# A change to a kernel

A Trainium2 kernel in raw Bass. Each change is traced through the code before it is run; then its result is given, and at the end why.

## The inputs

The reference program's inputs, by name, type and shape:

~~~text
x: float32 [16, 512, 512]
adj: float32 [16, 512, 512]
L0_gnn_router_w: float32 [512, 4]
L0_gnn_router_b: float32 [4]
L0_gnn_expert_w: float32 [4, 512, 512]
L0_gnn_bn_gamma: float32 [4, 512]
L0_gnn_bn_beta: float32 [4, 512]
L1_gnn_Wq: float32 [512, 512]
L1_gnn_Wk: float32 [512, 512]
L1_gnn_Wv: float32 [512, 512]
L1_gnn_Wo: float32 [512, 512]
~~~

## The kernel

This version passes the check below. Parts that the changes do not touch are left out, as marked.

~~~python
from contextlib import ExitStack
import concourse.bass as bass
from concourse import mybir
P = 128
ALU = mybir.AluOpType
ACT = mybir.ActivationFunctionType
AX = mybir.AxisListType
F32 = mybir.dt.float32
F32R = mybir.dt.float32r
U32 = mybir.dt.uint32
B, N, H = 16, 512, 512
NT = N // P
E = 4
HEADS, HD = 16, 32
G = HEADS // NT
J = 4
STEPS = G * NT
EPS = 1e-5
LOWEST = -3.0e38
QSCALE = float(H) ** -0.5 / 2.0
PARTS = ((0, 0), (0, 1), (1, 0))
SLOTS = ([("k", 2, 0)]
         + [("o", 0, -1), ("o", 1, -1), ("o", 2, -1), ("q", 2, 0), ("o", 3, -1), ("k", 3, 0), ("q", 3, 0)]
         + [("v", 0, 1), ("v", 1, 1), ("v", 2, 1), ("k", 0, 1), ("q", 0, 1), ("v", 3, 1), ("k", 1, 1), ("q", 1, 1)])
AHEAD = STEPS // 2
O_STEPS = {s: i for s, (kind, i, _) in enumerate(SLOTS) if kind == "o"}
O_ADDED = {s + 1: i for s, i in O_STEPS.items()}
O_NORMED = {s + 2: i for s, i in O_STEPS.items()}
X_LOADS = {2: 0, 4: 1, 5: 2, 6: 3}
Y_STEPS = {5: 0, 6: 1, 7: 2, 8: 3}
RELU_STEPS = {1: (0,), 2: (1, 2), 3: (3,)}
Y_NORMED = {s + 1: i for s, i in Y_STEPS.items()}
XT_EARLY, XT_MIDDLE = {8: 0, 9: 1}, {9: 2, 10: 3}
OT_STEPS = {0: 3, 6: 0, 8: 1, 12: 2}
ACT_COPIES_3 = (3, 4, 5, 6)
def copies_act(b, s, n=0):
    return (3 * STEPS + len(ACT_COPIES_3)) * b + 3 * s + sum(x < s for x in ACT_COPIES_3) + n
def copies_dve(b, s):
    return (STEPS - len(ACT_COPIES_3)) * b + s - sum(x < s for x in ACT_COPIES_3)
def x1_tile(b, t):
    return (NT * (2 * b - 2) + t) % (NT + 1)
def residual_tile(b, t):
    return (NT * (2 * b + 1) + t) % (NT + 1)
def need(eng, sem, count):
    if not isinstance(count, int) or count > 0:
        eng.wait_ge(sem, count)
def f32(ap):
    return ap.bitcast(F32)
def gnn_program(nc, x, adj, adj_t, router_wt, router_b, expert_w, bn_gamma, bn_beta, WqT, WkT, WvT, WoT, out):
    outT_dram = nc.dram_tensor("outT_spill", [B, H, N], F32).ap()
    x1_dram = nc.dram_tensor("x1_spill", [B, N, H], F32).ap()
    def rows(dram, b):
        return dram[bass.ds(b, 1)].rearrange("o (t p) n -> p (o t) n", p=P)
    def row_tile(dram, b, t):
        return dram[bass.ds(b, 1), t * P:(t + 1) * P, :].rearrange("o p n -> p (o n)")
    with ExitStack() as ctx:
        sems = {}
        def sem(name):
            sems[name] = ctx.enter_context(nc.semaphore(name))
            return sems[name]
        def sb(stack, name, shape, dt=F32):
            return stack.enter_context(nc.sbuf_tensor(name, shape, dt))
        bank = [ctx.enter_context(nc.psum_tensor(f"bank{i}", [P, 512], F32)) for i in range(8)]
        ident = sb(ctx, "ident", [P, P])
# ... lines 65 to 67 left out
        wT = {m: [sb(ctx, f"w{m}T{p}", [P, NT, H], F32R) for p in range(2)] for m in "kqvo"}
# ... lines 69 to 109 left out
            prob = sb(l1, "prob", [P, 2, J, N])
            probT = sb(l1, "probT", [P, J, NT, 2 * P])
            adj_sb = sb(l1, "adj_sb", [P, NT, N])
            z = sb(l1, "z", [P, NT + 1, H])
            stage = {m: [sb(l1, f"stage_{m}{p}", [P, N], F32R) for p in range(2)] for m in "kq"}
# ... lines 115 to 175 left out
        xT_lo = sem("xT_lo")
        dense_ps = {m: sem(f"dense_ps_{m}") for m in "kqvo"}
        stage_hi = {m: sem(f"stage_hi_{m}") for m in "kq"}
        stage_lo = {m: sem(f"stage_lo_{m}") for m in "kq"}
        packed = {m: sem(f"packed_{m}") for m in "kq"}
        v_done = sem("v_done")
        s_ps = sem("s_ps")
        s_max = sem("s_max")
        neg_done = sem("neg_done")
        exp_done = sem("exp_done")
        p_ps = sem("p_ps")
        pT_act = sem("pT_act")
        pT_dve = sem("pT_dve")
# ... lines 189 to 194 left out
        r_sb = sem("r_sb")
        o_norm = sem("o_norm")
        oT_hi = sem("oT_hi")
        oT_lo = sem("oT_lo")
# ... lines 199 to 208 left out
        s_bank = (bank[0], bank[1], bank[2], bank[0])
        dense_bank = (bank[3], bank[7])
        t_bank, pv_bank = bank[4:6], bank[6]
        def by_block(ps):
            return ps[:, :].rearrange("p (h n) -> p h n", n=P)
        first_y_bank = (bank[3], bank[0], bank[1], bank[2])
        first_xT_bank = (bank[7], bank[4], bank[5], bank[6])
        last_o_bank = (dense_bank[0], dense_bank[1], s_bank[1], s_bank[2])
        y_bank = {t: dense_bank[(s + 1) % 2] for s, t in Y_STEPS.items()}
        xT_bank = {t: dense_bank[s % 2] for s, t in XT_EARLY.items()}
        xT_bank.update({t: dense_bank[(s + 1) % 2] for s, t in XT_MIDDLE.items()})
        def wait_apart(eng, sem, count):
            if isinstance(count, int):
                need(eng, sem, count)
            else:
                count = eng.to_reg(count)
                eng.wait_ge(ident_zero, 1)
                eng.wait_ge(sem, count)
        def layer0_over(eng):
            eng.wait_ge(outT_ps, NT * B)
            eng.wait_ge(outT_sb, NT * B)
            eng.wait_ge(outT_kept, B)
            eng.wait_ge(outT_spilled, 16 * B)
        def iterations(body):
            for b in range(B):
                body(b, b % 2, b == 0, b == B - 1)
        def is_live(slot, first, last):
            rel = SLOTS[slot][2]
            return not (rel < 0 and first) and not (rel > 0 and last)
        block = ctx.enter_context(nc.Block())
        @block.sync
        def _(sp):
            def load0(b):
                wait_apart(sp, x_lo, b)
                wait_apart(sp, x_added, 3 * b)
                sp.dma_start(x_raw[:, :, :], rows(x, b)).then_inc(x_in, 16)
                wait_apart(sp, adjT_lo, b)
                sp.dma_start(adj_raw[:, :, :], rows(adj_t, b)).then_inc(adj_in, 16)
            def spill_outT(b):
                wait_apart(sp, outT_sb, NT * b + NT)
                sp.dma_start(rows(outT_dram, b), outT[:, :, :]).then_inc(outT_spilled, 16)
# ... lines 250 to 265 left out
            def load_adj(b, t, reused):
                if reused:
                    wait_apart(sp, s_max, 64 * (b - 1) + J * (12 + t) + J)
                sp.dma_start(adj_sb[:, t, :], row_tile(adj, b, t)).then_inc(adj1_in[t], 16)
            def load_yT(b, par):
                wait_apart(sp, pv_ps, 8 * (b - 1))
                sp.dma_start(v[:, par, :, :], rows(outT_dram, b)).then_inc(yT_in, 16)
            def pack(m, b, g):
                ring = g % 2
                wait_apart(sp, s_ps, 64 * b + 16 * (g - 1))
                dst = kp if m == "k" else qp
                for half, split in ((0, stage_hi[m]), (1, stage_lo[m])):
                    wait_apart(sp, split, NT * b + g + 1)
                    for part in ((half, half + 2) if m == "k" else (2 * half, 2 * half + 1)):
                        sp.dma_start(f32(dst[part * HD:(part + 1) * HD, ring, :, :]).rearrange("p j n -> p (j n)"),
                                     f32(stage[m][half][:, :])).then_inc(packed[m], 16)
            def spill_x1(b):
                wait_apart(sp, x1_done, NT * b + NT)
                for t in range(NT):
                    sp.dma_start(row_tile(x1_dram, b, t), z[:, x1_tile(b, t), :]).then_inc(x1_spilled, 16)
            def load_x1(b, last):
                sp.wait_ge(x1_spilled, 64 * (b + 1 if last else b + 2))
                sp.wait_ge(xT_ps, NT * (b + 1 if last else b + 2))
                for t in range(NT):
                    if t == 0 or last:
                        need(sp, out_stored[NT - 1 if t == 0 else t - 1], 16 * b)
                    sp.dma_start(z[:, residual_tile(b, t), :], row_tile(x1_dram, b, t)).then_inc(x1_back, 16)
            layer0_over(sp)
# ... lines 294 to 301 left out
            def batch(b, par, first, last):
                if not last:
                    load_yT(b + 1, 1 - par)
                for s in range(STEPS):
                    kind, i, rel = SLOTS[s]
                    if kind in "kq" and is_live(s, first, last):
                        pack(kind, b + rel, i)
                    if s == 9 and not last:
                        spill_x1(b + 1)
                    if s >= 12 and not last:
                        load_adj(b + 1, s - 12, True)
                    if s == 13:
                        load_x1(b, last)
# ... lines 315 to 318 left out
        def _(pool):
            nc.gpsimd.memset(ident[:, :], 0.0).then_inc(ident_zero, 1)
            pool.wait_ge(ident_zero, 1)
            nc.gpsimd.affine_select(out=ident[:, :], in_=ident[:, :], compare_op=ALU.not_equal, fill=1.0,
                                    base=0, pattern=[[-1, P]], channel_multiplier=1).then_inc(consts_made, 1)
            nc.gpsimd.memset(minus_half[:, :], -0.5).then_inc(consts_made, 1)
# ... lines 325 to 337 left out
            def layer_norm_rstd(which, b, t, mv_sem, eps_sem, rstd_sem):
                wait_apart(pool, mv_sem, NT * b + t + 1)
                nc.gpsimd.tensor_scalar(veps[:, which, t % 2, :], mv_ln[:, which, t % 2, 1:2], EPS, None,
                                        ALU.add).then_inc(eps_sem, 1)
                pool.wait_ge(eps_sem, NT * b + t + 1)
                nc.gpsimd.tensor_tensor(rstd[:, which, t % 2, :], veps[:, which, t % 2, :],
                                        minus_half[:, 0:1], ALU.pow).then_inc(rstd_sem, 1)
            def softmax_weights(b, g):
                ring = g % 2
                n = 3 * (G * b + g)
                wait_apart(pool, exp_done, 64 * b + 16 * g + 16)
                nc.gpsimd.tensor_scalar(is_512[:, :], row_sum[:, ring, :], float(N), None,
                                        ALU.is_equal).then_inc(live_chain, 1)
# ... lines 351 to 362 left out
            def store_out(b, t):
                wait_apart(pool, f_done, NT * b + t + 1)
                pool.dma_start(row_tile(out, b, t), z[:, residual_tile(b, t), :]).then_inc(out_stored[t], 16)
            def load_x(b, t, first):
                if t == 0:
                    pool.wait_ge(x1_spilled, 64 * b)
                    pool.wait_ge(xT_ps, NT * b)
                else:
                    need(pool, out_stored[t - 1], 16 * (b - 1))
                pool.dma_start(z[:, x1_tile(b, t), :], row_tile(x, b, t)).then_inc(x1_x_in[t], 16)
# ... lines 373 to 377 left out
            def batch(b, par, first, last):
                for s in range(STEPS):
                    if s in X_LOADS and not last:
                        load_x(b + 1, X_LOADS[s], first)
                    if s % NT == 3:
                        softmax_weights(b, s // NT)
                    if s in O_ADDED and not first:
                        layer_norm_rstd(1, b - 1, O_ADDED[s], f_mv, f_eps, f_rstd)
                    if s in O_NORMED and not first:
                        store_out(b - 1, O_NORMED[s])
                    if s in Y_STEPS and not last:
                        layer_norm_rstd(0, b + 1, Y_STEPS[s], y_mv, y_eps, y_rstd)
# ... lines 390 to 392 left out
            for t in range(NT):
                store_out(B - 1, t)
        @block.tensor
        def _(pe):
            mm = nc.tensor.matmul
            def z_tiles(b):
                pe.wait_ge(x_lo, b + 1)
                pe.wait_ge(adjT_lo, b + 1)
                for i in range(NT):
                    if i == 1:
                        score_product(b)
                    for mt in range(NT):
                        for n, (a, c) in enumerate(PARTS):
                            ins = mm(z_bank[i][:, :], x_part[a][:, mt, i * P:(i + 1) * P], adjT[c][:, mt, :],
                                     start=(mt == 0 and n == 0), stop=(mt == NT - 1 and n == 2))
                    ins.then_inc(z_ps, 1)
            def out_tile(b, i):
                if i == 0:
                    pe.wait_ge(sel_lo, b + 1)
                if i < 2:
                    need(pe, outT_sb, NT * (b - 1) + 3 + i)
                else:
                    pe.wait_ge(outT_sb, NT * b + i - 1)
                ps = out_bank[i % 2]
                for ht in range(NT):
                    if i == 0:
                        pe.wait_ge(z_lo, NT * b + ht + 1)
                    for n, (a, c) in enumerate(PARTS):
                        ins = mm(ps[:, :], w_sel[a][:, ht, i * P:(i + 1) * P], zT[c][:, ht, :],
                                 start=(ht == 0 and n == 0), stop=(ht == NT - 1 and n == 2))
                ins.then_inc(outT_ps, 1)
            def score_product(b):
                pe.wait_ge(scored, E * b + E)
                need(pe, route, 5 * b)
                mm(score_bank[0:1, 0:E], inv_n[:, :], score_part[:, :], start=True, stop=True).then_inc(score_ps, 1)
            pe.wait_ge(consts_made, 5 + E)
            z_tiles(0)
            def batch0(b):
                for i in range(NT):
                    out_tile(b, i)
                z_tiles(b + 1)
# ... lines 434 to 437 left out
            pe.wait_ge(route, 5 * B)
            nc.tensor.transpose(onehot_bank[:, B * E:B * E + 2 * E * NT], gb_rows[:, :], ident[0:2 * E * NT, 0:2 * E * NT])
            mm(onehot_bank[:, 0:B * E], ones_row[:, :], onehot_row[:, :, :].rearrange("p b e -> p (b e)"),
               start=True, stop=True).then_inc(onehot_ps, 1)
            for i in range(NT):
                out_tile(B - 1, i)
            def y_rows(b, t, ps, par):
                pe.wait_ge(yT_relu, NT * b + NT)
                for kt in range(NT):
                    ins = nc.tensor.transpose(ps[:, kt * P:(kt + 1) * P],
                                              v[:, par, kt, t * P:(t + 1) * P], ident[:, :])
                ins.then_inc(y_ps, 1)
            def x1_transpose(b, t, ps):
                pe.wait_ge(x1_done, NT * b + t + 1)
                for ht in range(NT):
                    ins = nc.tensor.transpose(ps[:, ht * P:(ht + 1) * P],
                                              z[:, x1_tile(b, t), ht * P:(ht + 1) * P], ident[:, :])
                ins.then_inc(xT_ps, 1)
            def dense(kind, b, i, tiles, ps):
                if kind == "o" and i == 0:
                    pe.wait_ge(oT_lo, NT * b + tiles[-1] + 1)
                if kind == "v" and tiles[0] == 0:
                    pe.wait_ge(xT_lo, NT * b + i + 1)
                if kind == "k" and i == 0 and tiles[0] == 0:
                    pe.wait_ge(xT_lo, NT * b + NT)
                for t in tiles:
                    for n, (a, c) in enumerate(PARTS):
                        if kind in "kq":
                            w, m = wT[kind][a][:, t, i * P:(i + 1) * P], xT[c][:, t, :]
                        elif kind == "v":
                            w, m = xT[a][:, t, i * P:(i + 1) * P], wT["v"][c][:, t, :]
                        else:
                            w, m = oT[a][:, t, i * P:(i + 1) * P], wT["o"][c][:, t, :]
                        ins = mm(ps[:, :], w, m, start=(t == 0 and n == 0), stop=(t == NT - 1 and n == 2))
                if tiles[-1] == NT - 1:
                    ins.then_inc(dense_ps[kind], 1)
            def scores(b, s, heads):
                g, t = s // NT, s % NT
                if t == 0 and heads[0] == 0:
                    for m in "kq":
                        pe.wait_ge(packed[m], 64 * (NT * b + g + 1))
                if heads[0] == 0:
                    need(pe, s_max, 64 * b + J * s)
                else:
                    pe.wait_ge(s_max, 64 * b + J * s + 1)
                for j in heads:
                    mm(s_bank[j][:, :], qp[:, g % 2, j, t * P:(t + 1) * P], kp[:, g % 2, j, :],
                       start=True, stop=True).then_inc(s_ps, 1)
            def weigh_v(b, s, par):
                g, t = s // NT, s % NT
                if s == 1:
                    pe.wait_ge(v_done, NT * b + NT)
                if t == 1:
                    need(pe, o_norm, G * b + g)
                pe.wait_ge(pT_act, copies_act(b, s + 1))
                pe.wait_ge(pT_dve, copies_dve(b, s + 1))
                for mt in range(NT):
                    for j in range(J):
                        c = (g * J + j) * HD
                        ins = mm(pv_bank[j * HD:(j + 1) * HD, (t - 1) * P:(t + 1) * P], v[:, par, mt, c:c + HD],
                                 probT[:, j, mt, :], start=(mt == 0), stop=(mt == NT - 1), skip_group_check=True)
                ins.then_inc(pv_ps, 1)
            def spread_recip(b, g):
                pe.wait_ge(wide_done, G * b + g + 1)
                for t in range(NT):
                    ins = nc.tensor.transpose(t_bank[0][:, t * P:(t + 1) * P],
                                              recip_wide[:, J * t:J * t + J, :].rearrange("p a d -> p (a d)"),
                                              ident[:, :])
                ins.then_inc(r_ps, 1)
            def prob_transpose(b, s, j):
                pe.wait_ge(exp_done, 64 * b + J * s + j + 1)
                for mt in range(NT):
                    ins = nc.tensor.transpose(t_bank[j % 2][:, mt * P:(mt + 1) * P],
                                              prob[:, s % 2, j, mt * P:(mt + 1) * P], ident[:, :])
                ins.then_inc(p_ps, 1)
            def t_bank_freed(n, b, s):
                if n == 0 or (s - 1) % STEPS in ACT_COPIES_3:
                    need(pe, pT_act, copies_act(b, s))
                else:
                    need(pe, pT_dve, copies_dve(b, s))
            pe.wait_ge(w_lo, 4)
            for t in range(NT):
                y_rows(0, t, first_y_bank[t], 0)
            pe.wait_ge(outT_sb, NT * B)
            pe.wait_ge(bn_chain, BN_BANK)
            for t in range(2):
                x1_transpose(0, t, first_xT_bank[t])
            for s in range(AHEAD, STEPS):
                kind, i, _ = SLOTS[s]
                if s in (AHEAD + 1, AHEAD + 2):
                    x1_transpose(0, s - AHEAD + 1, first_xT_bank[s - AHEAD + 1])
                if s == AHEAD:
                    pe.wait_ge(y_sum, 1)
                elif s == AHEAD + 1:
                    pe.wait_ge(xT_lo, 1)
                else:
                    pe.wait_ge(freed[SLOTS[s - 2][0]], SLOTS[s - 2][1] + 1)
                dense(kind, 0, i, range(NT), dense_bank[s % 2])
            scores(0, 0, (0, 1, 2))
            scores(0, 0, (3,))
            def batch(b, par, first, last):
                reader = [(freed[SLOTS[s][0]], NT * b + SLOTS[s][1] + 1) for s in (STEPS - 2, STEPS - 1)]
                for s in range(STEPS):
                    kind, i, rel = SLOTS[s]
                    there = is_live(s, first, last)
                    other = (s + 1) % 2
                    group_end = s % NT == 0 and not (first and s == 0)
                    late = s in XT_EARLY
                    def next_scores(heads):
                        if s + 1 < STEPS:
                            scores(b, s + 1, heads)
                        elif not last:
                            scores(b + 1, 0, heads)
                    def dense_half(half):
                        if there:
                            if half == 0:
                                pe.wait_ge(*reader[s % 2])
                            dense(kind, b + rel, i, (2 * half, 2 * half + 1), dense_bank[s % 2])
                    next_scores((0, 1, 2))
                    if s in XT_EARLY and not last:
                        pe.wait_ge(*reader[s % 2])
                        x1_transpose(b + 1, XT_EARLY[s], dense_bank[s % 2])
                        reader[s % 2] = (xT_lo, NT * (b + 1) + XT_EARLY[s] + 1)
                    if not late:
                        dense_half(0)
                    if last and s == STEPS - 1:
                        dense("o", b, 1, range(NT - 1), last_o_bank[1])
                    if group_end:
                        t_bank_freed(0, b, s)
                        spread_recip(b if s else b - 1, s // NT - 1 if s else G - 1)
                    next_scores((3,))
                    if s > 0 and s % 2 == 0:
                        weigh_v(b, s - 1, par)
                    elif s == 0 and not first:
                        weigh_v(b - 1, STEPS - 1, 1 - par)
                    if group_end:
                        pe.wait_ge(r_sb, G * b + s // NT)
                    if not group_end:
                        t_bank_freed(0, b, s)
                    prob_transpose(b, s, 0)
                    t_bank_freed(1, b, s)
                    prob_transpose(b, s, 1)
                    if s in Y_STEPS and not last:
                        pe.wait_ge(*reader[other])
                        y_rows(b + 1, Y_STEPS[s], dense_bank[other], 1 - par)
                        reader[other] = (y_sum, NT * (b + 1) + Y_STEPS[s] + 1)
                    if s in XT_MIDDLE and not last:
                        pe.wait_ge(*reader[other])
                        x1_transpose(b + 1, XT_MIDDLE[s], dense_bank[other])
                        reader[other] = (xT_lo, NT * (b + 1) + XT_MIDDLE[s] + 1)
                    if not late:
                        dense_half(1)
                    if last and s == STEPS - 2:
                        for n in range(2):
                            pe.wait_ge(*reader[n])
                        dense("o", b, 0, range(NT - 1), last_o_bank[0])
                    if last and s == STEPS - 1:
                        pe.wait_ge(s_max, 64 * B)
                        dense("o", b, 2, range(NT - 1), last_o_bank[2])
                    pe.wait_ge(pT_act, copies_act(b, s, 1))
                    prob_transpose(b, s, 2)
                    pe.wait_ge(pT_act, copies_act(b, s, 2))
                    prob_transpose(b, s, 3)
                    if late:
                        dense_half(0)
                        dense_half(1)
                    if there:
                        reader[s % 2] = (freed[kind], NT * (b + rel) + i + 1)
            iterations(batch)
            pe.wait_ge(pT_act, copies_act(B, 0))
            spread_recip(B - 1, G - 1)
            weigh_v(B - 1, STEPS - 1, 1)
            dense("o", B - 1, 3, range(NT - 1), last_o_bank[3])
            for i in range(NT):
                dense("o", B - 1, i, (NT - 1,), last_o_bank[i])
        @block.scalar
        def _(act):
            def copy(dst, src, scale=1.0):
                return nc.scalar.activation(dst, src, ACT.Copy, scale=scale)
            def split_x(b):
                act.wait_ge(x_in, 16 * b + 16)
                need(act, z_ps, NT * b)
                copy(x_part[0][:, :, :], x_raw[:, :, :]).then_inc(x_hi, 1)
            def adjT_high(b):
                act.wait_ge(adj_in, 16 * b + 16)
                need(act, z_ps, NT * b)
                copy(adjT[0][:, :, :], adj_raw[:, :, :]).then_inc(adjT_hi, 1)
            def pick_expert(b):
                wait_apart(act, route, 5 * b + 4)
                no = act.value_load(index8[0:1, 0:1], min_val=0, max_val=E - 1)
                need(act, outT_ps, NT * b)
                copy(w_sel[0][:, :, :],
                     expert[:, bass.ds(no, 1), :, :].rearrange("p o t n -> p (o t) n")).then_inc(sel_hi, 1)
            def z_high(b, t):
                act.wait_ge(z_ps, NT * b + t + 1)
                need(act, outT_ps, NT * b)
                copy(zT[0][:, t, :], z_bank[t][:, :]).then_inc(z_hi, 1)
            def z_and_expert(b):
                z_high(b, 0)
                pick_expert(b)
                for t in range(1, NT):
                    z_high(b, t)
            def copy_outT(b, tiles=range(NT)):
                for t in tiles:
                    act.wait_ge(outT_ps, NT * b + t + 1)
                    if t == 0:
                        need(act, outT_spilled, 16 * b)
                        need(act, outT_st, NT * b)
                    copy(outT[:, t, :], out_bank[t % 2][:, :]).then_inc(outT_sb, 1)
            def weight_high(i):
                act.wait_ge(raw_in, 16 * i + 16)
                m = "kqvo"[i]
                copy(wT[m][0][:, :, :], w_raw[:, :, :], QSCALE if m == "q" else 1.0).then_inc(w_hi, 1)
            split_x(0)
            adjT_high(0)
# ... lines 653 to 658 left out
            def batch0(b):
                split_x(b + 1)
                adjT_high(b + 1)
                copy_outT(b)
                z_and_expert(b + 1)
# ... lines 664 to 671 left out
            def relu_yT(b, t, par):
                if t == 0:
                    act.wait_ge(yT_in, 16 * b + 16)
                nc.scalar.activation(v[:, par, t, :], v[:, par, t, :], ACT.Relu,
                                     bias=bn_bias[:, bass.ds(b, 1), t:t + 1].rearrange("p o c -> p (o c)"),
                                     scale=bn_scale[:, bass.ds(b, 1), t:t + 1].rearrange("p o c -> p (o c)")).then_inc(yT_relu, 1)
            def xT_high(b, t, ps):
                act.wait_ge(xT_ps, NT * b + t + 1)
                need(act, dense_ps["q"], NT * b)
                copy(xT[0][:, :, t * P:(t + 1) * P], by_block(ps)).then_inc(xT_hi, 1)
            def dense_out(s, b, par):
                kind, i, _ = SLOTS[s]
                ps = dense_bank[s % 2]
                act.wait_ge(dense_ps[kind], NT * b + i + 1)
                if kind == "v":
                    if i == 0:
                        act.wait_ge(y_ps, NT * b + NT)
                    copy(v[:, par, i, :], ps[:, :]).then_inc(v_done, 1)
                else:
                    need(act, packed[kind], 64 * (NT * b + i))
                    copy(stage[kind][0][:, :], ps[:, :]).then_inc(stage_hi[kind], 1)
            def exp(b, s, j):
                g, t = s // NT, s % NT
                if j == 0:
                    act.wait_ge(neg_done, 16 * b + s + 1)
                    if t == 0:
                        need(act, wide_done, G * b + g - 1)
                nc.scalar.activation(prob[:, s % 2, j, :], prob[:, s % 2, j, :], ACT.Exp, scale=2.0,
                                     bias=neg_max[:, s % 2, j:j + 1],
                                     accum_out=row_sum[:, g % 2, J * t + j:J * t + j + 1]).then_inc(exp_done, 1)
            def copy_probT(b, s, j):
                act.wait_ge(p_ps, 64 * b + J * s + j + 1)
                copy(probT[:, j, :, s % 2 * P:(s % 2 + 1) * P], by_block(t_bank[j % 2])).then_inc(pT_act, 1)
            def copy_recip(b, g):
                act.wait_ge(r_ps, G * b + g + 1)
                need(act, oT_lo, G * b + g)
                copy(recip[:, :], t_bank[0][:, :]).then_inc(r_sb, 1)
            def oT_high(b, g):
                act.wait_ge(o_norm, G * b + g + 1)
                if g == 0:
                    need(act, dense_ps["o"], NT * b)
                copy(oT[0][:, g, :], recip[:, :]).then_inc(oT_hi, 1)
            act.wait_ge(bn_ready, 1)
            for t in range(NT):
                relu_yT(0, t, 0)
            for t in range(NT):
                xT_high(0, t, first_xT_bank[t])
            for s in range(AHEAD, STEPS):
                dense_out(s, 0, 0)
            for j in range(J):
                exp(0, 0, j)
            def batch(b, par, first, last):
                for s in range(STEPS):
                    nb, ns = (b, s + 1) if s + 1 < STEPS else (b + 1, 0)
                    ahead = not (last and ns == 0)
                    group_end = s % NT == 0 and not (first and s == 0)
                    gb, gg = (b, s // NT - 1) if s > 0 else (b - 1, G - 1)
                    if group_end:
                        copy_recip(gb, gg)
                    if s in XT_EARLY and not last:
                        xT_high(b + 1, XT_EARLY[s], xT_bank[XT_EARLY[s]])
                    copy_probT(b, s, 0)
                    copy_probT(b, s, 1)
                    if s in OT_STEPS and not (first and s == 0):
                        oT_high(b if s else b - 1, OT_STEPS[s])
                    if s in XT_MIDDLE and not last:
                        xT_high(b + 1, XT_MIDDLE[s], xT_bank[XT_MIDDLE[s]])
                    if ahead:
                        exp(nb, ns, 0)
                        exp(nb, ns, 1)
                    copy_probT(b, s, 2)
                    if s in ACT_COPIES_3:
                        copy_probT(b, s, 3)
                    kind, i, rel = SLOTS[s]
                    if kind != "o" and is_live(s, first, last):
                        dense_out(s, b + rel, 1 - par)
                    if ahead:
                        exp(nb, ns, 2)
                        exp(nb, ns, 3)
                    if s in RELU_STEPS and not last:
                        for t in RELU_STEPS[s]:
                            relu_yT(b + 1, t, 1 - par)
# ... lines 754 to 757 left out
        def _(dve):
            tt = nc.vector.tensor_tensor
            def low(dst, ps, hi):
                return tt(dst, ps, f32(hi), ALU.subtract)
            def sum_x(b):
                dve.wait_ge(x_in, 16 * b + 16)
                tt(x_sum[:, :], x_raw[:, 0, :], x_raw[:, 1, :], ALU.add).then_inc(x_added, 1)
                for t in (2, 3):
                    dve.wait_ge(x_added, 3 * b + t - 1)
                    tt(x_sum[:, :], x_sum[:, :], x_raw[:, t, :], ALU.add).then_inc(x_added, 1)
            def adjT_low(b):
                need(dve, z_ps, NT * b)
                dve.wait_ge(adjT_hi, b + 1)
                tt(adjT[1][:, :, :], adj_raw[:, :, :], f32(adjT[0][:, :, :]), ALU.subtract).then_inc(adjT_lo, 1)
            def x_low(b):
                need(dve, z_ps, NT * b)
                dve.wait_ge(x_hi, b + 1)
                tt(x_part[1][:, :, :], x_raw[:, :, :], f32(x_part[0][:, :, :]), ALU.subtract).then_inc(x_lo, 1)
            def score(b):
                need(dve, score_ps, b)
                need(dve, route, 5 * b)
                wait_apart(dve, x_added, 3 * b + 3)
                for e in range(E):
                    wait_apart(dve, scored, E * b + e - 1)
                    nc.vector.tensor_tensor_reduce(product_bank[e % 2][:, :], x_sum[:, :], rw[:, e, :], 1.0, 0.0, ALU.mult, ALU.add,
                                                   score_part[:, e:e + 1]).then_inc(scored, 1)
# ... lines 784 to 798 left out
            def sel_low(b):
                wait_apart(dve, route, 5 * b + 4)
                no = dve.value_load(index8[0:1, 0:1], min_val=0, max_val=E - 1)
                dve.wait_ge(sel_hi, b + 1)
                tt(w_sel[1][:, :, :], expert[:, bass.ds(no, 1), :, :].rearrange("p o t n -> p (o t) n"),
                   f32(w_sel[0][:, :, :]), ALU.subtract).then_inc(sel_lo, 1)
            def z_low(b, tiles=range(NT)):
                need(dve, outT_ps, NT * b)
                for t in tiles:
                    dve.wait_ge(z_hi, NT * b + t + 1)
                    low(zT[1][:, t, :], z_bank[t][:, :], zT[0][:, t, :]).then_inc(z_lo, 1)
            def out_stats(b, t):
                dve.wait_ge(outT_sb, NT * b + t + 1)
                nc.vector.bn_stats(st_bn[:, t, :], outT[:, t, :]).then_inc(outT_st, 1)
                wait_apart(dve, outT_st, NT * b + t + 1)
                if t == 0:
                    wait_apart(dve, outT_kept, b)
                nc.vector.bn_aggr(mv_now[:, t, :], st_bn[:, t, :]).then_inc(outT_mv, 1)
            def keep_stats(b):
                dve.wait_ge(outT_mv, NT * b + NT)
                nc.vector.tensor_copy(mv[:, bass.ds(b, 1), :].rearrange("p o c -> p (o c)"),
                                      mv_now[:, :, :].rearrange("p t c -> p (t c)")).then_inc(outT_kept, 1)
# ... lines 821 to 847 left out
            def weight_low(i):
                m = "kqvo"[i]
                dve.wait_ge(w_hi, i + 1)
                if m == "q":
                    ins = nc.vector.scalar_tensor_tensor(out=wT[m][1][:, :, :], in0=w_raw[:, :, :], scalar=QSCALE,
                                                         in1=f32(wT[m][0][:, :, :]), op0=ALU.mult, op1=ALU.subtract)
                else:
                    ins = tt(wT[m][1][:, :, :], w_raw[:, :, :], f32(wT[m][0][:, :, :]), ALU.subtract)
                ins.then_inc(w_lo, 1)
            batch0(0)
            for b in range(1, 5):
# ... lines 859 to 862 left out
            chain = [0]
            def link(ins):
                chain[0] += 1
                ins.then_inc(bn_chain, 1)
                dve.wait_ge(bn_chain, chain[0])
            dve.wait_ge(onehot_ps, 1)
# ... lines 869 to 904 left out
                link(nc.vector.tensor_reduce(dst[:, :, :], prod_b, AX.X, ALU.add))
            dve.wait_ge(bn_chain, chain[0])
            nc.vector.memset(veps[:, :, :, :], 1.0).then_inc(bn_ready, 1)
            layer0_over(dve)
            def norm_stats(which, b, t, sum_sem, st_sem, mv_sem, rstd_sem):
                dve.wait_ge(sum_sem, NT * b + t + 1)
                tile = (residual_tile if which else x1_tile)(b, t)
                nc.vector.bn_stats(st_ln[:, which, t % 2, :], z[:, tile, :]).then_inc(st_sem, 1)
                wait_apart(dve, st_sem, NT * b + t + 1)
                nc.vector.bn_aggr(mv_ln[:, which, t % 2, :], st_ln[:, which, t % 2, :]).then_inc(mv_sem, 1)
            def normalise(which, b, t, rstd_sem, done_sem):
                dve.wait_ge(rstd_sem, NT * b + t + 1)
                tile = (residual_tile if which else x1_tile)(b, t)
                nc.vector.tensor_scalar(z[:, tile, :], z[:, tile, :], mv_ln[:, which, t % 2, 0:1],
                                        rstd[:, which, t % 2, 0:1], ALU.subtract, ALU.mult).then_inc(done_sem, 1)
            def add_y(b, t, ps):
                dve.wait_ge(x1_x_in[t], 16 * b + 16)
                dve.wait_ge(y_ps, NT * b + t + 1)
                tile = x1_tile(b, t)
                tt(z[:, tile, :], ps[:, :], z[:, tile, :], ALU.add).then_inc(y_sum, 1)
            def x1_stats(b, t):
                norm_stats(0, b, t, y_sum, y_st, y_mv, y_rstd)
            def x1_norm(b, t):
                normalise(0, b, t, y_rstd, x1_done)
            def xT_low(b, t, ps):
                dve.wait_ge(xT_hi, NT * b + t + 1)
                low(xT[1][:, :, t * P:(t + 1) * P], by_block(ps),
                    xT[0][:, :, t * P:(t + 1) * P]).then_inc(xT_lo, 1)
            def stage_low(s, b):
                kind, i, _ = SLOTS[s]
                dve.wait_ge(stage_hi[kind], NT * b + i + 1)
                low(stage[kind][1][:, :], dense_bank[s % 2][:, :], stage[kind][0][:, :]).then_inc(stage_lo[kind], 1)
            def bias_and_max(b, s, heads):
                g, t = s // NT, s % NT
                if heads[0] == 0:
                    dve.wait_ge(adj1_in[t], 16 * b + 16)
                    need(dve, p_ps, 64 * b + J * (s - 1))
                    if t == 0:
                        need(dve, live_chain, 3 * (G * b + g - 1))
                for j in heads:
                    wait_apart(dve, s_ps, 64 * b + J * s + j + 1)
                    nc.vector.tensor_tensor_reduce(prob[:, s % 2, j, :], s_bank[j][:, :], adj_sb[:, t, :], 1.0, LOWEST,
                                                   ALU.add, ALU.max,
                                                   row_max[:, g % 2, J * t + j:J * t + j + 1]).then_inc(s_max, 1)
            def negate_max(b, s):
                g, t = s // NT, s % NT
                dve.wait_ge(s_max, 64 * b + J * s + J)
                need(dve, exp_done, 64 * b + J * (s - 1))
                nc.vector.tensor_scalar(neg_max[:, s % 2, :], row_max[:, g % 2, J * t:J * t + J], -2.0, None,
                                        ALU.mult).then_inc(neg_done, 1)
            def copy_probT(b, s, j):
                dve.wait_ge(p_ps, 64 * b + J * s + j + 1)
                nc.vector.tensor_copy(probT[:, j, :, s % 2 * P:(s % 2 + 1) * P],
                                      by_block(t_bank[j % 2])).then_inc(pT_dve, 1)
            def inverse_sum(b, g):
                dve.wait_ge(exp_done, 64 * b + 16 * g + 16)
                need(dve, wide_done, G * b + g)
                nc.vector.reciprocal(inv_sum[:, :], row_sum[:, g % 2, :]).then_inc(inv_half, 1)
                dve.wait_ge(live_chain, 3 * (G * b + g) + 3)
                dve.wait_ge(inv_half, G * b + g + 1)
                nc.vector.tensor_tensor(zeros_inv[:, :], live[:, :], inv_sum[:, :], ALU.mult).then_inc(inv_done, 1)
            def weigh(b, g):
                dve.wait_ge(r_sb, G * b + g + 1)
                dve.wait_ge(pv_ps, 8 * b + 2 * g + 2)
                tt(recip[:, :], pv_bank[:, :], recip[:, :], ALU.mult).then_inc(o_norm, 1)
            def oT_low(b, g):
                dve.wait_ge(oT_hi, G * b + g + 1)
                low(oT[1][:, g, :], recip[:, :], oT[0][:, g, :]).then_inc(oT_lo, 1)
            def add_residual(b, t, ps):
                dve.wait_ge(x1_back, 64 * b + 64)
                dve.wait_ge(dense_ps["o"], NT * b + t + 1)
                tile = residual_tile(b, t)
                tt(z[:, tile, :], ps[:, :], z[:, tile, :], ALU.add).then_inc(f_sum, 1)
            def out_stats1(b, t):
                norm_stats(1, b, t, f_sum, f_st, f_mv, f_rstd)
            def out_norm(b, t):
                normalise(1, b, t, f_rstd, f_done)
# ... lines 982 to 989 left out
            for t in (NT - 2, NT - 1):
                xT_low(0, t, first_xT_bank[t])
            for s in range(AHEAD, STEPS):
                if SLOTS[s][0] != "v":
                    stage_low(s, 0)
# ... lines 995 to 997 left out
            def batch(b, par, first, last):
                for s in range(STEPS):
                    nb, ns = (b, s + 1) if s + 1 < STEPS else (b + 1, 0)
                    ahead = not (last and ns == 0)
                    group_end = s % NT == 0 and not (first and s == 0)
                    gb, gg = (b, s // NT - 1) if s > 0 else (b - 1, G - 1)
                    if ahead:
                        bias_and_max(nb, ns, (0,))
                    if s > 0 and s - 1 not in ACT_COPIES_3:
                        copy_probT(b, s - 1, 3)
                    elif s == 0 and not first:
                        copy_probT(b - 1, STEPS - 1, 3)
                    if ahead:
                        bias_and_max(nb, ns, (1, 2))
                    if s > 0:
                        (kind, i, rel), there = SLOTS[s - 1], is_live(s - 1, first, last)
                    else:
                        (kind, i, _), rel, there = SLOTS[STEPS - 1], 0, not first
                    if kind in "kq" and there:
                        stage_low((s - 1) % STEPS, b + rel)
                    if ahead:
                        bias_and_max(nb, ns, (3,))
                        negate_max(nb, ns)
                    if s in XT_EARLY and not last:
                        xT_low(b + 1, XT_EARLY[s], xT_bank[XT_EARLY[s]])
                    if kind == "o" and there:
                        add_residual(b - 1, i, dense_bank[(s - 1) % 2])
                        out_stats1(b - 1, i)
                    if s in O_NORMED and not first:
                        out_norm(b - 1, O_NORMED[s])
                    if s in Y_NORMED and not last:
                        x1_norm(b + 1, Y_NORMED[s])
                    if s % NT == 3:
                        inverse_sum(b, s // NT)
                    if s > 1 and s - 1 in OT_STEPS:
                        oT_low(b, OT_STEPS[s - 1])
                    if group_end:
                        weigh(gb, gg)
                    if s == 0 and not first:
                        oT_low(b - 1, OT_STEPS[s])
                    if s in Y_STEPS and not last:
                        add_y(b + 1, Y_STEPS[s], y_bank[Y_STEPS[s]])
                        x1_stats(b + 1, Y_STEPS[s])
                    if s in XT_MIDDLE and not last:
                        xT_low(b + 1, XT_MIDDLE[s], xT_bank[XT_MIDDLE[s]])
            iterations(batch)
            copy_probT(B - 1, STEPS - 1, 3)
            weigh(B - 1, G - 1)
            oT_low(B - 1, G - 1)
# ... lines 1047 to 1052 left out
BN_VAR = 16
BN_BANK = 2
_INS = ["x", "adj", "L0_gnn_router_w", "L0_gnn_router_b", "L0_gnn_expert_w", "L0_gnn_bn_gamma", "L0_gnn_bn_beta",
        "L1_gnn_Wq", "L1_gnn_Wk", "L1_gnn_Wv", "L1_gnn_Wo"]
_LAID = _INS[:2] + ["adj_t"] + _INS[2:]
def kernel(**inputs):
# ... lines 1059 to 1071 left out
    for name in _LAID:
        a = _np.ascontiguousarray(given[name])
        arrays[f"in_{name}_dram"] = a
        args.append(nc.dram_tensor(f"in_{name}_dram", a.shape, _mybir.dt.from_np(a.dtype), kind="ExternalInput").ap())
    args.append(nc.dram_tensor("out_0_dram", (B, N, H), _mybir.dt.from_np(_np.dtype("float32")),
# ... lines 1077 to 1081 left out
~~~

## The check

Each version is built for the chip and then run in the instruction-level simulator with its race detector on. The run must end, and the outputs must be finite and agree with the reference within bounds. A version can fail by a data race, a semaphore race, a deadlock, NaN or inf, wrong values, a read of memory that it has not written, or a refusal by the build. The simulator fills memory that was never written with NaN and refuses most reads of bytes that still belong to an earlier tile.

## Change 1, to the kernel above

~~~diff
--- before.py
+++ after.py
@@ -471,16 +471,33 @@
                         ins = mm(ps[:, :], w, m, start=(t == 0 and n == 0), stop=(t == NT - 1 and n == 2))
                 if tiles[-1] == NT - 1:
                     ins.then_inc(dense_ps[kind], 1)
+            def dense_product(kind, b, i, n, ps):
+                t, (a, c) = n // 3, PARTS[n % 3]
+                if kind == "o" and i == 0 and n % 3 == 0:
+                    pe.wait_ge(oT_lo, NT * b + t + 1)
+                if kind == "v" and n == 0:
+                    pe.wait_ge(xT_lo, NT * b + i + 1)
+                if kind == "k" and i == 0 and n == 0:
+                    pe.wait_ge(xT_lo, NT * b + NT)
+                if kind in "kq":
+                    w, m = wT[kind][a][:, t, i * P:(i + 1) * P], xT[c][:, t, :]
+                elif kind == "v":
+                    w, m = xT[a][:, t, i * P:(i + 1) * P], wT["v"][c][:, t, :]
+                else:
+                    w, m = oT[a][:, t, i * P:(i + 1) * P], wT["o"][c][:, t, :]
+                ins = mm(ps[:, :], w, m, start=(n == 0), stop=(n == 3 * NT - 1))
+                if n == 3 * NT - 1:
+                    ins.then_inc(dense_ps[kind], 1)
             def scores(b, s, heads):
                 g, t = s // NT, s % NT
                 if t == 0 and heads[0] == 0:
                     for m in "kq":
                         pe.wait_ge(packed[m], 64 * (NT * b + g + 1))
-                if heads[0] == 0:
-                    need(pe, s_max, 64 * b + J * s)
-                else:
-                    pe.wait_ge(s_max, 64 * b + J * s + 1)
                 for j in heads:
+                    if j == 3:
+                        pe.wait_ge(s_max, 64 * b + J * s + 1)
+                    else:
+                        need(pe, s_max, 64 * b + (J * s if j == 0 else J * (s - 1) + j + 1))
                     mm(s_bank[j][:, :], qp[:, g % 2, j, t * P:(t + 1) * P], kp[:, g % 2, j, :],
                        start=True, stop=True).then_inc(s_ps, 1)
             def weigh_v(b, s, par):
@@ -504,12 +521,13 @@
                                               recip_wide[:, J * t:J * t + J, :].rearrange("p a d -> p (a d)"),
                                               ident[:, :])
                 ins.then_inc(r_ps, 1)
-            def prob_transpose(b, s, j):
-                pe.wait_ge(exp_done, 64 * b + J * s + j + 1)
-                for mt in range(NT):
-                    ins = nc.tensor.transpose(t_bank[j % 2][:, mt * P:(mt + 1) * P],
-                                              prob[:, s % 2, j, mt * P:(mt + 1) * P], ident[:, :])
-                ins.then_inc(p_ps, 1)
+            def prob_block(b, s, j, mt):
+                if mt == 0:
+                    pe.wait_ge(exp_done, 64 * b + J * s + j + 1)
+                ins = nc.tensor.transpose(t_bank[j % 2][:, mt * P:(mt + 1) * P],
+                                          prob[:, s % 2, j, mt * P:(mt + 1) * P], ident[:, :])
+                if mt == NT - 1:
+                    ins.then_inc(p_ps, 1)
             def t_bank_freed(n, b, s):
                 if n == 0 or (s - 1) % STEPS in ACT_COPIES_3:
                     need(pe, pT_act, copies_act(b, s))
@@ -535,6 +553,7 @@
                 dense(kind, 0, i, range(NT), dense_bank[s % 2])
             scores(0, 0, (0, 1, 2))
             scores(0, 0, (3,))
+            scores(0, 1, (0, 1, 2))
             def batch(b, par, first, last):
                 reader = [(freed[SLOTS[s][0]], NT * b + SLOTS[s][1] + 1) for s in (STEPS - 2, STEPS - 1)]
                 for s in range(STEPS):
@@ -542,41 +561,58 @@
                     there = is_live(s, first, last)
                     other = (s + 1) % 2
                     group_end = s % NT == 0 and not (first and s == 0)
-                    late = s in XT_EARLY
-                    def next_scores(heads):
-                        if s + 1 < STEPS:
-                            scores(b, s + 1, heads)
+                    late = s in XT_EARLY and not last
+                    def next_score(j, ahead):
+                        if s + ahead < STEPS:
+                            scores(b, s + ahead, (j,))
                         elif not last:
-                            scores(b + 1, 0, heads)
-                    def dense_half(half):
+                            scores(b + 1, s + ahead - STEPS, (j,))
+                    def project(first_product, count):
                         if there:
-                            if half == 0:
+                            if first_product == 0:
                                 pe.wait_ge(*reader[s % 2])
-                            dense(kind, b + rel, i, (2 * half, 2 * half + 1), dense_bank[s % 2])
-                    next_scores((0, 1, 2))
-                    if s in XT_EARLY and not last:
+                            for n in range(first_product, first_product + count):
+                                dense_product(kind, b + rel, i, n, dense_bank[s % 2])
+                    def transpose_and_project(j, first_product):
+                        for mt in range(NT):
+                            prob_block(b, s, j, mt)
+                            project(first_product + mt, 1)
+                    def transpose_alone(j):
+                        for mt in range(NT):
+                            prob_block(b, s, j, mt)
+                    if late:
                         pe.wait_ge(*reader[s % 2])
                         x1_transpose(b + 1, XT_EARLY[s], dense_bank[s % 2])
                         reader[s % 2] = (xT_lo, NT * (b + 1) + XT_EARLY[s] + 1)
-                    if not late:
-                        dense_half(0)
+                    t_bank_freed(0, b, s)
+                    if group_end:
+                        spread_recip(b if s else b - 1, s // NT - 1 if s else G - 1)
+                        if not late:
+                            project(0, 4)
                     if last and s == STEPS - 1:
                         dense("o", b, 1, range(NT - 1), last_o_bank[1])
+                    if group_end or late:
+                        next_score(3, 1)
                     if group_end:
-                        t_bank_freed(0, b, s)
-                        spread_recip(b if s else b - 1, s // NT - 1 if s else G - 1)
-                    next_scores((3,))
+                        pe.wait_ge(r_sb, G * b + s // NT)
+                    if late:
+                        transpose_alone(0)
+                    elif group_end:
+                        transpose_and_project(0, 4)
+                    else:
+                        transpose_and_project(0, 0)
+                        next_score(3, 1)
                     if s > 0 and s % 2 == 0:
                         weigh_v(b, s - 1, par)
                     elif s == 0 and not first:
                         weigh_v(b - 1, STEPS - 1, 1 - par)
-                    if group_end:
-                        pe.wait_ge(r_sb, G * b + s // NT)
-                    if not group_end:
-                        t_bank_freed(0, b, s)
-                    prob_transpose(b, s, 0)
                     t_bank_freed(1, b, s)
-                    prob_transpose(b, s, 1)
+                    if late:
+                        transpose_alone(1)
+                    elif group_end:
+                        transpose_and_project(1, 8)
+                    else:
+                        transpose_and_project(1, 4)
                     if s in Y_STEPS and not last:
                         pe.wait_ge(*reader[other])
                         y_rows(b + 1, Y_STEPS[s], dense_bank[other], 1 - par)
@@ -585,8 +621,6 @@
                         pe.wait_ge(*reader[other])
                         x1_transpose(b + 1, XT_MIDDLE[s], dense_bank[other])
                         reader[other] = (xT_lo, NT * (b + 1) + XT_MIDDLE[s] + 1)
-                    if not late:
-                        dense_half(1)
                     if last and s == STEPS - 2:
                         for n in range(2):
                             pe.wait_ge(*reader[n])
@@ -595,12 +629,18 @@
                         pe.wait_ge(s_max, 64 * B)
                         dense("o", b, 2, range(NT - 1), last_o_bank[2])
                     pe.wait_ge(pT_act, copies_act(b, s, 1))
-                    prob_transpose(b, s, 2)
+                    if late:
+                        transpose_and_project(2, 0)
+                        project(4, 8)
+                    elif group_end:
+                        transpose_alone(2)
+                    else:
+                        transpose_and_project(2, 8)
                     pe.wait_ge(pT_act, copies_act(b, s, 2))
-                    prob_transpose(b, s, 3)
-                    if late:
-                        dense_half(0)
-                        dense_half(1)
+                    for mt in range(NT):
+                        prob_block(b, s, 3, mt)
+                        if mt < J - 1:
+                            next_score(mt, 2)
                     if there:
                         reader[s % 2] = (freed[kind], NT * (b + rel) + i + 1)
             iterations(batch)
@@ -938,10 +978,10 @@
                 g, t = s // NT, s % NT
                 if heads[0] == 0:
                     dve.wait_ge(adj1_in[t], 16 * b + 16)
-                    need(dve, p_ps, 64 * b + J * (s - 1))
                     if t == 0:
                         need(dve, live_chain, 3 * (G * b + g - 1))
                 for j in heads:
+                    need(dve, p_ps, 64 * b + J * (s - 2) + j + 1)
                     wait_apart(dve, s_ps, 64 * b + J * s + j + 1)
                     nc.vector.tensor_tensor_reduce(prob[:, s % 2, j, :], s_bank[j][:, :], adj_sb[:, t, :], 1.0, LOWEST,
                                                    ALU.add, ALU.max,
~~~

### Trace

1. The diff, hunk by hunk.
 - `dense_product` is new: one product n of 12 per call, with t = n // 3, writing the dense banks 3 and 7.
 - `scores` gets per-head waits on `s_max`; it writes banks 0, 1, 2, 0.
 - `prob_transpose` becomes `prob_block`, one block per call, with `p_ps` incremented at mt 3 (banks 4 and 5).
 - The tensor prologue adds `scores(0, 1, (0, 1, 2))`.
 - The step body is reordered. Heads 0 to 2 are issued two steps ahead and head 3 one step ahead. Products are interleaved with transposes. `weigh_v` now stands behind the head 0 transposes. `late` gains `and not last`.
 - In `bias_and_max`, the wait on `p_ps` moves inside the head loop as `64 * b + J * (s - 2) + j + 1`.

2. `dense_product` counts. An ordinary step calls 0-3, 4-7, 8-11. A group end calls `project(0, 4)`, then 4-7, then 8-11. A late step calls 0-3, then `project(4, 8)`. Each gives 12 products, with start at n = 0, stop at n = 11 and one increment. In the last batch slots 8 and 9 have rel 1, so `there` is false and dropping `late` loses nothing. For "o" with i = 0, the wait at n = 0, 3, 6, 9 is `oT_lo` for t + 1, which covers each tile before it is read.

3. Can a score overwrite a bank still being read?
 - Bank 0, head 0 of step s waits for `64b + 4s`, so head 3 of s-1 is consumed.
 - Head 1 waits for `64b + 4(s-1) + 2` and head 2 for `+ 3`, each the read of its own bank.
 - Head 3 waits for `64b + 4s + 1`, head 0 of the same step.
 - Issue order is (0; 0,1,2,3), (1; 0,1,2), then (s+1; 3), (s+2; 0,1,2). Thus `s_ps` still counts heads in order, across the batch edge too: step 14 issues (b+1, 0; 0-2) and step 15 issues head 3. These waits close it.

4. Is `prob` safe under the new wait? `bias_and_max` at s = 2, j = 0 waits for `p_ps` 1, which is step 0, head 0. At s = 0 of batch b it waits for 64b - 7, which is step 14, head 0 of batch b-1. Its buffer half is s % 2, so this is exactly the previous reader. At s = 0 and 1 of batch 0 the counts are at most 0 and are skipped. Closed by the count.

5. Does looking two steps ahead deadlock?
 - At the end of tensor step s, head 0 of s+2 waits for `s_max` 64b + 4(s+2). That needs head 3 of s+1, processed in vector iteration s.
 - Its score was issued earlier in tensor step s by `next_score(3, 1)`. Its `p_ps` wait is for (s-1, 3), finished in the previous step.
 - Before it, the vector queue needs `copy_probT(b, s - 1, 3)` and `stage_low` of slot s-1, both fed by step s-1.
 - `packed` for group 2 is needed at the end of step 6 (slots 0 and 4), group 3 at the end of step 10 (slots 6 and 7), and group 0 of b+1 at the end of step 14 (slots 11 and 12). `pack` for q0 waits for `s_ps` 64b + 48, reached in step 10.
 No cycle appears. The prologue needs `s_max` 4 from vector lines left out (995 to 997); they are not guessed at.

6. Transpose banks: head 0 follows `t_bank_freed(0, b, s)`, and at a group end also `r_sb`. Head 1 follows `t_bank_freed(1, b, s)`. Heads 2 and 3 follow `copies_act(b, s, 1)` and `(…, 2)`. Each waits for the previous copy out of its bank, so banks 4 and 5 are ordered.

7. The moved `weigh_v`: who overwrites `probT` behind it? The allocation is `probT = sb(l1, "probT", [P, J, NT, 2 * P])`, with one half per step parity. `weigh_v` reads `probT[:, j, mt, :]`, all 256 columns, both halves. The scalar engine writes `probT[:, j, :, s % 2 * P:(s % 2 + 1) * P]` after one wait, `act.wait_ge(p_ps, 64 * b + J * s + j + 1)`.

 Before the change, an even step issued `weigh_v(b, s - 1, par)` first and `prob_transpose(b, s, 0)` after it. Matmuls complete in program order, by the Trainium skill's page "TensorE: Matmul & The Clock Gate", so `p_ps` for (s, 0) also proved the `weigh_v` reads over. That was the only guard of this overwrite.

8. Now batch 0, step 2 by hand.
 - The tensor queue issues `transpose_and_project(0, 0)`. Block mt = 3 raises `p_ps` to 4 * 2 + 0 + 1 = 9.
 - Then come product 3, `next_score(3, 1)` with its wait on `s_max` 13, and only then `weigh_v(0, 1, 0)`.
 - `weigh_v` waits for `v_done` 4, `pT_act` copies_act(0, 2) = 6 and `pT_dve` copies_dve(0, 2) = 2, then reads `probT[:, 0, mt, 0:256]` for mt 0 to 3.
 - The scalar queue in iteration 2 runs `copy_probT(0, 2, 0)`. It waits for `p_ps` 9 and writes `probT[:, 0, :, 0:128]`.

 Those columns hold the step 0 weights that `weigh_v` is about to read. Does another wait hold the copy back? At s = 2 there is no `copy_recip`, no `xT_high` and no `oT_high`; `copy_probT` has no wait on `pv_ps`. `weigh_v` waits only for earlier copies, and count 6 is reached before this one. Nothing orders the write against the read. The two can overlap, or the copy can run first and put step 2 weights in place of step 0.

9. How far does it extend? Head 1 is still behind `weigh_v`, so its `p_ps` guards its own columns. Head 0 is exposed at every even step: 4, 6, ..., 14, and 0 of later batches through `weigh_v(b - 1, STEPS - 1, 1 - par)`. Odd steps issue no `weigh_v`; their head 0 writes columns 128 to 255, and the previous even step already finished its reads. Wrong values would follow from the same overwrite.

10. Remaining places. `spread_recip` keeps `t_bank_freed(0, b, s)` before it and the `r_sb` wait before head 0. The last batch's early "o" products go to banks 3 and 7 after `reader`, and bank 1 after `s_max` 64 * B. `x1_transpose` keeps its `reader` wait. No second fault is seen.

11. Weighing: the score banks, `prob`, packing and product counts hold. The head 0 write to `probT` has lost its order against the `weigh_v` reads, first at batch 0, step 2, independent of input values. The race detector should report this before outputs are compared, so a data race is forecast, with wrong values as its consequence.

Verdict before the run: it fails with a data race (chance of passing: 3 in 100).

### Result

The version failed with a data race.

~~~text
RaceCondition: Single-core race (core 0)
WRITE(probT) without proper synchronization with prior op READ(probT) which is PE instruction #1747, but this WRITE is only synchronized with PE instructions through #1745.
Prior Instruction I-3354 :  PE Matmult wait:S[pT_dve]>=2 out=[dt.float32@bank6_set:[[512, 32], [1, 256]]] in=[dt.float32@probT_set:[[4096, 128], [1, 256]], dt.float32@v_set:[[4096, 128], [1, 32]]] start_tensor_calc=True stop_tensor_calc=False tile_size=(128, 32) tile_position=(0, 0) 
Current Instruction I-18854 : ACT Activation wait:S[p_ps]>=9 out=[dt.float32@probT_set:[[4096, 128], [256, 4], [1, 128]]] in=[dt.float32@bank4_set:[[512, 128], [1, 512]], 0, 1, 0] func=ActivationFunctionType.Copy  update:S[pT_act]++1
~~~

## Trying a fix

Steps 7 and 8 of the trace found this fault. READ(probT) is a `weigh_v(0, 1, 0)` product, whose `pT_dve` wait is 2; WRITE(probT) is scalar `copy_probT(0, 2, 0)`, released by `p_ps` 9. The scalar queue must also wait for `pv_ps` 8b + s/2 at even steps.

~~~diff
--- before.py
+++ after.py
@@ -742,4 +742,6 @@
             def copy_probT(b, s, j):
                 act.wait_ge(p_ps, 64 * b + J * s + j + 1)
+                if j == 0 and s % 2 == 0:
+                    need(act, pv_ps, 8 * b + s // 2)
                 copy(probT[:, j, :, s % 2 * P:(s % 2 + 1) * P], by_block(t_bank[j % 2])).then_inc(pT_act, 1)
             def copy_recip(b, g):
~~~

Count 8b + s/2 is raised by the `weigh_v` of the same even step, so the head 0 write follows its reads; at odd steps `p_ps` still proves them over. The added edge could close a cycle, but `weigh_v` needs only earlier probability copies, `o_norm` of an earlier step and `v_done`, none behind the waiting copy. All `pv_ps` increments come from one in-order queue. The left-out prologue lines and a hidden second fault remain as risks. Chance of passing: 88 in 100.

The patched version passed the check.

The run confirms the repair: this fault is gone and no second one shows; the patched version was not run on a chip. The wait cures it and keeps the change's order, giving up the overlap of the head 0 copy with `weigh_v` at even steps. "must also wait" is too strong: issuing `weigh_v` before those transposes would do. "needs only" omits waits ahead of it in its queue, such as `s_max` 13. No other place needs mending.

## Why change 1 failed

The Trainium skill's page "TensorE: Matmul & The Clock Gate" states that matmuls complete in program order. Of the other matmuls, a count raised by a transpose therefore proves reads over only for those issued before it. Before the change `weigh_v` stood there, so `p_ps` protected `probT`. A chip could be harmed too, depending on timing: `weigh_v` can be held behind `s_max` 13 while the copy is free to overwrite its operand (not run).

The trace in hindsight. Steps 7 and 8 decided it, naming the write, its wait and the reads that the message reports.

Step 8 has one false detail: "Then come product 3". Slot 2 is `("o", 1, -1)` and batch 0 is first, so `is_live` is false and `project` issues nothing. Only the head 3 score lies between, which fits the gap from #1745 to #1747. The conclusion stands.

The other counts recompute: `s_max` 13, `pT_act` 6, `pT_dve` 2, and 64b - 7 in step 4. Step 5 left the vector prologue open; the patched version keeps the two-step lookahead and ends its run, which settles that doubt. The later even steps of step 9 were not reported separately; the patch covers them with the same wait. No second fault was named, and none showed.

To carry over. When matmuls are moved behind an instruction on the tensor queue that raises a semaphore, check each wait for that count: it may also have been the only proof that those matmuls had finished reading a buffer that the waiting engine overwrites.
